# A change to a kernel

A Trainium2 kernel in raw Bass. Each change is traced through the code before it is run; then its result is given, and at the end why.

## The inputs

The reference program's inputs, by name, type and shape:

~~~text
x: float32 [4, 512, 256]
ctx_1024: float32 [4, 512, 256]
g_xattn: float32 [1]
g_ffn: float32 [1]
L0_xattn_Wq: float32 [256, 256]
L0_xattn_bq: float32 [256]
L0_xattn_Wk: float32 [256, 256]
L0_xattn_bk: float32 [256]
L0_xattn_Wv: float32 [256, 256]
L0_xattn_bv: float32 [256]
L0_xattn_Wf: float32 [16, 64]
L0_xattn_bf: float32 [64]
L0_xattn_Wo: float32 [256, 256]
L0_xattn_bo: float32 [256]
L0_ffn_index_b: int32 [512]
L0_ffn_index_t: int32 [512]
L0_ffn_sw1: float32 [128, 256]
L0_ffn_sb1: float32 [128]
L0_ffn_sw2: float32 [128, 256]
L0_ffn_sb2: float32 [128]
L0_ffn_sw3: float32 [256, 128]
L0_ffn_sb3: float32 [256]
L0_ffn_s_ln_g: float32 [128]
L0_ffn_s_ln_b: float32 [128]
L0_ffn_sg_w: float32 [1, 256]
L0_ffn_sg_b: float32 [1]
L0_ffn_eg_w: float32 [8, 256]
L0_ffn_eg_b: float32 [8]
L0_ffn_exp_bias: float32 [8]
L0_ffn_ew1: float32 [8, 128, 256]
L0_ffn_eb1: float32 [8, 128]
L0_ffn_ew2: float32 [8, 128, 256]
L0_ffn_eb2: float32 [8, 128]
L0_ffn_ew3: float32 [8, 256, 128]
L0_ffn_eb3: float32 [8, 256]
L0_ffn_sel_ln_g: float32 [128]
L0_ffn_sel_ln_b: float32 [128]
~~~

## The kernel

This version passes the check below. Parts that the changes do not touch are left out, as marked.

~~~python
from contextlib import ExitStack
import concourse.bass as bass
from concourse import mybir
P = 128
F32 = mybir.dt.float32
F32R = mybir.dt.float32r
BF16 = mybir.dt.bfloat16
I32 = mybir.dt.int32
U32 = mybir.dt.uint32
ALU = mybir.AluOpType
ACT = mybir.ActivationFunctionType
AX_X = mybir.AxisListType.X
LN_EPS = 1e-5
ATT_EPS = 1e-8
def flamingo_block(nc, x, ctx_t, w_q, w_k, w_v, w_o, w_f_diag, rows_a, rows_b, cols, sw12, sw3, w_gate, ew, eb, index,
                   ident, part_mask, out):
    NB, S, D = 4, 512, x.shape[1]
    N = NB * S
    T = S // P
    KD = D // P
    HD, FD = 16, w_f_diag.shape[1] // 8
    PAIRS = D // (2 * HD)
    PG = PAIRS // KD
    H = sw3.shape[0]
    E = w_gate.shape[1] - 1
    EP = E // 2
    MT = index.shape[2]
    M = MT * P
    EC = ew.shape[1]
# ... lines 30 to 34 left out
    scratch_x1 = nc.dram_tensor("scratch_x1", (N, D), F32).ap()
# ... lines 36 to 40 left out
    with ExitStack() as ctx:
        def sb(name, shape, dt=F32):
            return ctx.enter_context(nc.sbuf_tensor(name, shape, dt))
        def sb_split(name, shape):
            return sb(name + "_hi", shape, F32R), sb(name + "_lo", shape, F32R)
        def sem(name):
            return ctx.enter_context(nc.semaphore(name))
        wq2, wk2, wv2, wo2 = (sb_split(n, [P, KD, D]) for n in ("wq", "wk", "wv", "wo"))
        wf2 = sb_split("wf", [P, 8 * FD])
        sw12_2 = sb_split("sw12s", [P, KD, 2 * H])
        sw3_2 = sb_split("sw3s", [P, D])
        ew2 = sb_split("ews", [P, EC, 512])
# ... lines 53 to 56 left out
        wg_sb = sb("wg_sb", [P, KD, E + 1])
# ... lines 58 to 60 left out
        ones3 = sb("ones3", [P, P], BF16)
        bias3 = sb("bias3", [P, 2 * H + D], BF16)
        eb3p = sb("eb3p", [3 * E, 512], BF16)
        eb_st = sb("eb_st", [3 * E, 512])
# ... lines 65 to 70 stand in the diff
        ctx_sb = sb("ctx_sb", [P, KD, S])
        ctx2 = sb_split("ctx", [P, KD, S])
        kT2 = sb_split("kT", [P, KD, S])
        vv = sb("vv", [P, T, D])
        x_cur = sb("x_cur", [P, T, D])
        nm_cur = sb("nm_cur", [P, T])
        rs_cur = sb("rs_cur", [P, T])
        xn = sb("xn", [P, T, D])
        xnT2 = sb_split("xnT", [P, KD, S])
        qT2 = sb_split("qT", [P, KD, S])
        full = sb("full", [P, KD, S])
# ... lines 82 to 103 left out
        ve3 = sb("ve3", [P, T])
        nm3 = sb("nm3", [P, T])
        rs3 = sb("rs3", [P, T])
        xg, shg = (qf[:, 2 * n:2 * n + 2, :].rearrange("p a n -> p (a n)").rearrange("p (t d) -> p t d", t=MT)
# ... lines 108 to 114 stand in the diff
        sgm, hum, hzm, znm = (vv[:, n, :].rearrange("p (i h) -> p i h", i=2) for n in range(4))
        zfm = kf_sum[:, S:S + 2 * P].rearrange("p (i q) -> p i q", i=2)
        zTm2 = tuple(a[:, 1, :].rearrange("p (i q) -> p i q", q=P) for a in aT2)
        idx_i = sb("idx_i", [P, 2, MT], I32)
        idf = sb("idf", [P, 8, MT])
        gidx = sb("gidx", [P, MT], U32)
# ... lines 121 to 126 left out
        lg = sb("lg", [P, MT, E + 1])
        sc = sb("sc", [P, MT, E + 1])
        sx = sb("sx", [P, MT, E])
        rank_w = sb("rank_w", [P, MT, E])
        eq = sb("eq", [P, MT, E])
# ... lines 132 to 137 stand in the diff
        swt = sb("swt", [P, 2, MT])
        cw = sb("cw", [P, 2, MT])
        ohT = sb("ohT", [3 * E, MT, P], BF16)
        stm = sb("stm", [P, MT, 6])
        mvm = sb("mvm", [P, MT, 2])
        vem = sb("vem", [P, MT])
        nmm = sb("nmm", [P, MT])
# ... lines 145 to 150 stand in the diff
        def quarters(b):
            return b[:].rearrange("p (t d) -> p t d", t=4)
        in_wk, in_ctx_a, in_ctx_b, in_ctx, in_pm, in_wv, in_x0, in_x, in_cols, in_rows, in_id, in_wq, in_wf, in_wo, in_ffn, in_moe, in_wg, in_idx, in_ew = (
            sem(n) for n in ("in_wk", "in_ctx_a", "in_ctx_b", "in_ctx", "in_pm", "in_wv", "in_x0", "in_x", "in_cols", "in_rows", "in_id", "in_wq",
                             "in_wf", "in_wo", "in_ffn", "in_moe", "in_wg", "in_idx", "in_ew"))
        x1_stored, sh_stored, out_stored, xg_in, shg_in, scattered = (
            sem(n) for n in ("x1_stored", "sh_stored", "out_stored", "xg_in", "shg_in", "scattered"))
        consts_ready, tanh_ready, tbo_ready, bf_consts, parts = (
            sem(n) for n in ("consts_ready", "tanh_ready", "tbo_ready", "bf_consts", "parts"))
        st1_ready, mv1_ready, ve_ready = (sem(n) for n in ("st1_ready", "mv1_ready", "ve_ready"))
        x_cur_in, cur_ready, held, pool_held, act_held = (
            sem(n) for n in ("x_cur_in", "cur_ready", "held", "pool_held", "act_held"))
        (w_hi, w_lo, ctx0_hi, ctx_hi, ctx_ready, ew_hi, ew_lo, kT_hi, kT_ready, xnT_hi, xnT_ready, qT_hi, qT_ready,
         aT_hi, aT_ready) = (
            sem(n) for n in ("w_hi", "w_lo", "ctx0_hi", "ctx_hi", "ctx_ready", "ew_hi", "ew_lo", "kT_hi", "kT_ready",
                             "xnT_hi", "xnT_ready", "qT_hi", "qT_ready", "aT_hi", "aT_ready"))
        pe_k, pe_v, pe_xt, pe_q, pe_kf, pe_qf, pe_kv, pe_kvt, pe_den, pe_num, pe_wo = (
            sem(n) for n in ("pe_k", "pe_v", "pe_xt", "pe_q", "pe_kf", "pe_qf", "pe_kv", "pe_kvt", "pe_den", "pe_num", "pe_wo"))
        (xn_ready, xb_ready, v_ready, kf_added, kf_ready, kfs_part, kfs_ready, qf_ready, kvs_ready, kvd_zero, kvd_ready,
         den_ready, rden_ready, at_ready, x1_ready) = (
            sem(n) for n in ("xn_ready", "xb_ready", "v_ready", "kf_added", "kf_ready", "kfs_part", "kfs_ready",
                             "qf_ready", "kvs_ready", "kvd_zero", "kvd_ready", "den_ready", "rden_ready", "at_ready",
                             "x1_ready"))
        st2_ready, mv2_ready = (sem(n) for n in ("st2_ready", "mv2_ready"))
        pe_h, pe_zt, pe_y = (sem(n) for n in ("pe_h", "pe_zt", "pe_y"))
        (sg_ready, hu_ready, hz_ready, st3_ready, mv3_ready, ve3_ready, rs3_ready,
         zn_ready, z_hi, zT_ready, sh_ready, yo_ready) = (
            sem(n) for n in ("sg_ready", "hu_ready", "hz_ready", "st3_ready",
                             "mv3_ready", "ve3_ready", "rs3_ready", "zn_ready", "z_hi", "zT_ready", "sh_ready",
                             "yo_ready"))
# ... lines 181 to 193 stand in the diff
                             "pe_ztm", "zm_hi", "zTm_ready", "pe_ym", "y_part", "base_ready", "fin_ready"))
        block = ctx.enter_context(nc.Block())
        def row(a, n):
            return rows_sb[:, a:a + n]
# ... lines 198 to 203 left out
        def bcl(a, n):
            return a.unsqueeze(2).to_broadcast([P, a.shape[1], n])
# ... lines 206 to 213 left out
        def _(sp):
# ... lines 215 to 217 left out
            for k in range(KD):
                sp.dma_start(ctx_sb[:, k, :], ctx_v[:, k, 0:S]).then_inc((in_ctx_a, in_ctx_b)[k], 16)
            sp.dma_start(xs[:, 0:T, :], xv[:, 0:T, :]).then_inc(in_x0, 16)
            for n in range(1, 4):
                src = (w_v, w_q, w_f_diag)[n - 1]
                sp.dma_start(SPLITS[n][0], src if n == 3 else by_k(src)).then_inc(SPLITS[n][2], 16)
# ... lines 224 to 228 left out
            for n in range(3):
                sp.dma_start(eb_st[n * E:n * E + E, :], eb).then_inc(in_moe, 16)
            sp.dma_start(xs[:, T:NB * T, :], xv[:, T:NB * T, :]).then_inc(in_x, 16)
# ... lines 232 to 234 left out
            def load_cur(b):
                sp.dma_start(x_cur[:], xs[:, bass.ds(b * T, T), :]).then_inc(x_cur_in, 16)
            def load_batch(b):
                sp.wait_ge(ctx_ready, b + 1)
                sp.dma_start(ctx_sb[:], ctx_v[:, :, bass.ds(b * S, S)]).then_inc(in_ctx, 16)
                sp.wait_ge(ew_lo, ECB * b)
                sp.dma_start(ew_st[:], ew[:, bass.ds(b * ECB, ECB), :]).then_inc(in_ew, 16)
            def store_x1(b):
                sp.wait_ge(x1_ready, 2 * b + 2)
                sp.dma_start(s1[:, bass.ds(b * T, T), :], x1[:, bass.ds(b * T, T), :]).then_inc(x1_stored, 16)
# ... lines 245 to 258 left out
            with sp.Fori(0, NB) as b:
                sp.wait_ge(sh_ready, 2 * b + 4)
                sp.dma_start(s2[:, bass.ds(b * T, T), :], sh).then_inc(sh_stored, 16)
                sp.wait_ge(yo_ready, 2 * b + 4)
                sp.dma_start(o[:, bass.ds(b * T, T), :], yo).then_inc(out_stored, 16)
            sp.wait_ge(scattered, 16 * MT)
        @block.tensor
        def _(pe):
            def mm3(dst, lhs, rhs, start, stop):
                pe.matmul(dst, lhs[0], rhs[0], start=start, stop=False)
                pe.matmul(dst, lhs[1], rhs[0], start=False, stop=False)
                return pe.matmul(dst, lhs[0], rhs[1], start=False, stop=stop)
            def cut(pair, *at):
                return tuple(a[at] for a in pair)
            ALL = slice(None)
            def tok(t):
                return slice(t * P, (t + 1) * P)
            def transposes(src, dst, k, done):
                for t in range(T):
                    last = pe.transpose(dst[:, t * P:(t + 1) * P], src[:, t, k * P:(k + 1) * P], ident_sb[:])
# ... lines 279 to 285 left out
            def out_proj(b, dsts):
                pe.wait_ge(aT_ready, 2 * b + 2)
                for n, dst in enumerate(dsts):
                    for t in (2 * n, 2 * n + 1):
                        for k in range(KD):
                            last = mm3(halves(dst)[:, t % 2, :], cut(aT2, ALL, k, tok(t)), cut(wo2, ALL, k),
# ... lines 292 to 303 left out
            def attention(b, first):
# ... lines 305 to 308 left out
                for k in range(KD):
                    if first:
                        pe.wait_ge(ctx_ready, k + 1)
                    for m in range(KD):
                        last = mm3(bank[6 + m][:], cut(wk2, ALL, k, tok(m)), cut(ctx2, ALL, k), k == 0, k == KD - 1)
# ... lines 314 to 317 left out
                for n in range(2):
                    if not first:
                        pe.wait_ge(xnT_hi, 2 * b + 1 + n)
                    for t in (2 * n, 2 * n + 1):
                        for k in range(KD):
                            last = mm3(halves(bank[n])[:, t % 2, :], cut(ctx2, ALL, k, tok(t)), cut(wv2, ALL, k),
# ... lines 324 to 335 left out
                for m in range(KD):
                    pe.wait_ge(kT_hi, 2 * b + 1 + m)
                    for k in range(KD):
                        last = mm3(bank[6 + m][:], cut(wq2, ALL, k, tok(m)), cut(xnT2, ALL, k), k == 0, k == KD - 1)
# ... lines 340 to 368 left out
                for c in range(KD):
                    for g in range(PG):
                        p = PG * c + g
                        last = pe.matmul(quarters(bank[6])[32 * g:32 * g + 32, KD + c, :], ones_sb[:],
                                         kf_sum[:, P * p:P * (p + 1)], start=True, stop=True)
                last.then_inc(pe_kv, 1)
                query_features(b, 6)
                pe.wait_ge(kvs_ready, b + 1)
                for n in range(2 * KD):
                    last = pe.transpose(quarters(bank[6])[:, n, :], kvs[:, n, :], ident_sb[:])
                last.then_inc(pe_kvt, 1)
# ... lines 380 to 384 left out
                for n in (1, 0):
                    for c in range(KD):
                        if n:
                            pe.wait_ge(qf_ready, 8 * b + 6 + 2 * c)
                        for g in range(PG):
                            last = pe.matmul(bank[2 + 2 * c + n][32 * g:32 * g + 32, :], kvd[:, KD * n + c, g, :],
                                             qf[:, PG * c + g, :], start=True, stop=True)
                        last.then_inc(pe_den if n else pe_num, 1)
# ... lines 393 to 398 left out
            def ffn_up(b, n):
                for t in (2 * n, 2 * n + 1):
                    dst = halves(bank[6 + n])[:, t % 2, :]
                    bias(dst, R_SB)
                    for k in range(KD):
                        last = mm3(dst, cut(xnT2, ALL, k, tok(t)), cut(sw12_2, ALL, k), False, k == KD - 1)
                last.then_inc(pe_h, 1)
# ... lines 406 to 410 left out
            def z_t(b):
                pe.wait_ge(zn_ready, 4 * b + 4)
                for t in range(T):
                    last = pe.transpose(bank[4][:, t * P:(t + 1) * P], zn[:, t, :], ident_sb[:])
                last.then_inc(pe_zt, 1)
            def ffn_down(b):
                pe.wait_ge(zT_ready, b + 1)
                pe.wait_ge(x1_ready, 2 * NB)
                for n in range(2):
                    pe.wait_ge(sh_ready, 2 * b + 1 + n)
                    pe.wait_ge(yo_ready, 2 * b + 1 + n)
                    for t in (2 * n, 2 * n + 1):
                        dst = halves(bank[2 + n])[:, t % 2, :]
                        bias(dst, R_SB + 2 * H)
                        last = mm3(dst, cut(zT2, ALL, tok(t)), cut(sw3_2, ALL), False, True)
                    last.then_inc(pe_y, 1)
# ... lines 427 to 435 left out
            with pe.Fori(1, NB - 1) as b:
# ... lines 437 to 439 left out
                ffn_down(b - 1)
            z_t(NB - 2)
            ffn_down(NB - 2)
            pe.wait_ge(xgn_ready, 1)
# ... lines 444 to 450 stand in the diff
                for k in range(KD):
                    last = pe.matmul(bank[7][:, t * (E + 1):(t + 1) * (E + 1)], full[:, k, t * P:(t + 1) * P],
# ... lines 453 to 464 stand in the diff
                    pe.wait_ge(ebs_ready, t)
                pe.matmul(bank[7][:], ohT[:, t, :], eb3p[:], start=True, stop=True).then_inc(pe_eb, 1)
            def z_expert_t(t):
                pe.wait_ge(znm_ready, t + 1)
                if t:
                    pe.wait_ge(zm_hi, t)
# ... lines 471 to 473 left out
            def expert_down(t):
                pe.wait_ge(zTm_ready, t + 1)
                for j in range(EP):
                    u = EP * t + j
                    if down_before[u] is not None:
                        before, jb = down_before[u] // EP, down_before[u] % EP
                        if jb < 2:
                            pe.wait_ge(y_pick, 4 * before + 2 * jb + 2)
                        else:
                            pe.wait_ge(y_part, 4 * before + 2 * jb - 2)
                    elif t and j == 0:
                        pe.wait_ge(h_pick, 4 * MT)
                        pe.wait_ge(h_part, 4 * MT)
                    mm3(down_bank[u][:], cut(zTm2, ALL, t % 2), cut(ew2, ALL, KD * EP + j), True, True)\
                        .then_inc(pe_ym, 1)
# ... lines 489 to 492 left out
            for j in range(2):
                expert_up(0, j)
            pe.wait_ge(oh3_ready, 1)
            bank7_bf = bank[7][:].bitcast(BF16)
            for t in range(MT):
# ... lines 498 to 513 stand in the diff
            z_expert_t(0)
            for t in range(MT):
                if t + 2 < MT:
                    for j in range(EP):
                        expert_up(t + 2, j)
                expert_down(t)
        @block.scalar
        def _(act):
            act.sem_inc(sh_ready, 2)
            act.sem_inc(sh_stored, 16)
            def weight_hi(n):
                st, w, s_, v = SPLITS[n]
                act.wait_ge(s_, v)
                act.activation(w[0][:], st, ACT.Copy).then_inc(w_hi, 1)
            def split_evac(dst, m, src, hi_sem, b=None):
                kw = {} if b is None else {"bias": b}
                f = ACT.Copy if b is None else ACT.Identity
                act.activation(dst[0][:, m, :], src[:], f, **kw)
                act.activation(full[:, m, :], src[:], f, **kw).then_inc(hi_sem, 1)
            weight_hi(0)
            for k in range(KD):
                act.wait_ge((in_ctx_a, in_ctx_b)[k], 16)
                act.activation(ctx2[0][:, k, :], ctx_sb[:, k, :], ACT.Copy).then_inc(ctx0_hi, 1)
            for n in range(1, 4):
                weight_hi(n)
            def rows_evac(n, low_taken, total, src=(bank[0], bank[1])):
                for k in range(KD):
                    act.wait_ge(pe_xt, 2 * n + 1 + k)
                    act.wait_ge(low_taken, total + k)
                    split_evac(xnT2, k, src[k], xnT_hi)
# ... lines 544 to 549 left out
            def output_hi(b, v_total):
                act.wait_ge(pe_v, v_total)
                act.sem_inc(act_held, 1)
                for c in range(KD):
                    act.wait_ge(at_ready, 2 * b + 1 + c)
                    act.activation(aT2[0][:, c, :], at[:, c, :], ACT.Copy).then_inc(aT_hi, 1)
            def expert_hi(b):
                act.wait_ge(in_ew, 16 * b + 16)
                act.sem_inc(act_held, 1)
                for n in range(ECB):
                    act.activation(ew2[0][:, b * ECB + n, :], ew_st[:, n, :], ACT.Copy).then_inc(ew_hi, 1)
            def attention(b, first):
# ... lines 562 to 572 stand in the diff
                for m in range(KD):
                    act.wait_ge(pe_q, 2 * b + 1 + m)
                    if first:
                        act.wait_ge(xnT_ready, 1 + m)
# ... lines 577 to 583 left out
                for p in range(PAIRS):
                    if p == 2:
                        expert_hi(b)
                    if p == 6:
                        act.wait_ge(pe_kv, b + 1)
                        act.activation(kvs[:], quarters(bank[6]), ACT.Copy).then_inc(kvs_ready, 1)
# ... lines 590 to 602 left out
            def rows_hi(n):
                for k in range(KD):
                    act.wait_ge(pe_xt, 2 * n + 1 + k)
                    act.activation(xnT2[0][:, k, :], bank[k][:], ACT.Copy).then_inc(xnT_hi, 1)
            def gate_sigmoid(b, n, first=False):
# ... lines 608 to 610 left out
                act.activation(sg[:, 2 * n:2 * n + 2, :], halves(bank[6 + n])[:, :, 0:H], ACT.Sigmoid).then_inc(sg_ready, 1)
            def z_evac(b):
                act.wait_ge(pe_zt, b + 1)
                act.activation(z_full, bank[4][:], ACT.Identity, bias=col(C_SB), scale=col(C_SG))
                act.activation(zT2[0], bank[4][:], ACT.Identity, bias=col(C_SB), scale=col(C_SG)).then_inc(z_hi, 1)
            def shared_evac(b):
                for n in range(2):
                    act.wait_ge(pe_y, 2 * b + 1 + n)
                    act.wait_ge(sh_stored, 16 * b + 16)
                    act.activation(sh[:, 2 * n:2 * n + 2, :], halves(bank[2 + n]), ACT.Copy).then_inc(sh_ready, 1)
# ... lines 621 to 626 left out
            with act.Fori(1, NB - 1) as b:
                rows_hi(b + (NB + 1))
                z_evac(b - 1)
                gate_sigmoid(b + 1, 0)
                gate_sigmoid(b + 1, 1)
                shared_evac(b - 1)
# ... lines 633 to 639 stand in the diff
            act.wait_ge(gate_added, 1)
            act.activation(sc[:], lg[:], ACT.Sigmoid).then_inc(sc_ready, 1)
            act.wait_ge(pe_oht, 1)
            act.activation(ohT[:], bank[7][:].bitcast(BF16)[0:3 * E, 0:MT * P].rearrange("p (t q) -> p t q", t=MT),
                           ACT.Copy).then_inc(ohT_ready, 1)
# ... lines 645 to 666 stand in the diff
            def expert_z(t):
                act.wait_ge(pe_ztm, t + 1)
                if t >= 2:
                    act.wait_ge(zTm_ready, t - 1)
                    act.wait_ge(pe_ym, EP * (t - 1))
# ... lines 672 to 682 stand in the diff
            for t in range(1, MT):
                expert_gate(t)
                if t + 1 < MT:
                    pick_hidden(t + 1)
# ... lines 687 to 690 left out
        def _(dve):
            def low(dst, whole, hi, done):
                return dve.tensor_tensor(dst, whole, hi.bitcast(F32), ALU.subtract).then_inc(done, 1)
            def stats(src, st, mv, n, st_sem, mv_sem, total, by_register):
                for t in range(n):
                    last = dve.bn_stats(st[:, t, :], src(t))
                last.then_inc(st_sem, 1)
                aggregate(st, mv, n, st_sem, mv_sem, total, total, by_register)
            def aggregate(st, mv, n, st_sem, mv_sem, st_total, mv_total, by_register):
# ... lines 700 to 702 left out
                for t in range(n):
                    last = dve.bn_aggr(mv[:, t, :], st[:, t, :])
                last.then_inc(mv_sem, 1)
# ... lines 706 to 717 left out
            def bf16_parts(whole, dst, m1, m2, count):
                for n, m in enumerate((m1, m2)):
                    dve.tensor_copy(dst, whole).then_inc(parts, 1)
                    dve.wait_ge(parts, count + 2 * n + 1)
                    dve.scalar_tensor_tensor(whole, dst, m, whole, ALU.mult, ALU.add).then_inc(parts, 1)
                    dve.wait_ge(parts, count + 2 * n + 2)
                dve.tensor_copy(dst, whole).then_inc(parts, 1)
            dve.sem_inc(yo_ready, 2)
# ... lines 726 to 731 left out
            def link(sem_, ins):
                step[0] += 1
                ins.then_inc(sem_, 1)
# ... lines 735 to 752 left out
            dve.wait_ge(tanh_ready, 1)
            dve.tensor_scalar(tbo[:], row(R_BO, D), tanh_g[:, 0:1], None, ALU.mult).then_inc(tbo_ready, 1)
# ... lines 755 to 793 left out
            def attention(b, first):
# ... lines 795 to 817 left out
                src = bank[6][:].rearrange("p (n g d) -> p (n g) d", n=2 * KD, g=PG)
                dst = kvd[:].rearrange("p n g d -> p (n g) d")
                for a in range(2):
                    dve.tensor_copy(dst[64 * a:64 * a + 64, :, HD * a:HD * a + HD],
                                    src[64 * a:64 * a + 64, :, HD * a:HD * a + HD]).then_inc(kvd_ready, 1)
                if first:
                    index_rows()
                for c in range(KD):
# ... lines 826 to 829 left out
                    dve.tensor_tensor(at[:, c, :], bank[2 + 2 * c][:], at[:, c, :], ALU.mult).then_inc(at_ready, 1)
# ... lines 831 to 845 left out
            def swiglu_stats(b):
# ... lines 847 to 849 left out
                dve.tensor_scalar(ve3[:], mv3[:, :, 1], LN_EPS, None, ALU.add).then_inc(ve3_ready, 1)
                dve.tensor_scalar(nm3[:], mv3[:, :, 0], -1.0, None, ALU.mult).then_inc(ve3_ready, 1)
# ... lines 852 to 863 left out
            def shared_out(b):
                for n in range(2):
                    dve.wait_ge(sh_ready, 2 * b + 3 + n)
                    dve.wait_ge(out_stored, 16 * b + 16)
                    dve.scalar_tensor_tensor(yo[:, 2 * n:2 * n + 2, :], halves(bank[2 + n]), tanh_g[:, 1:2],
                                             x1[:, bass.ds(b * T + 2 * n, 2), :], ALU.mult, ALU.add).then_inc(yo_ready, 1)
# ... lines 870 to 875 left out
            with dve.Fori(1, NB - 1) as b:
# ... lines 877 to 880 left out
                shared_out(b - 1)
            step[0] = 0
            dve.wait_ge(xg_in, 16 * MT)
            for t in range(MT):
                last = dve.bn_stats(stg[:, t, :], xg[:, t, :])
            link(dve_g, last)
            for t in range(MT):
                last = dve.bn_aggr(mvg[:, t, :], stg[:, t, :])
            link(dve_g, last)
            link(dve_g, dve.tensor_scalar(veg[:], mvg[:, :, 1], LN_EPS, None, ALU.add))
            link(dve_g, dve.tensor_scalar(nmg[:], mvg[:, :, 0], -1.0, None, ALU.mult))
            swiglu_stats(NB - 1)
            dve.wait_ge(rsg_ready, 1)
            for t in range(MT):
                last = dve.tensor_scalar(xgn[:, t, :], xg[:, t, :], nmg[:, t:t + 1], rsg[:, t:t + 1], ALU.add, ALU.mult)
# ... lines 896 to 901 stand in the diff
            dve.wait_ge(pe_gate, 1)
            dve.tensor_tensor(lg[:], bank[7][:, 0:MT * (E + 1)].rearrange("p (t e) -> p t e", t=MT),
                              bc(row2(R_GB, E + 1), MT), ALU.add).then_inc(gate_added, 1)
            step[0] = 0
            dve.wait_ge(sc_ready, 1)
            dve.wait_ge(rank_ready, E)
            link(route_step, dve.tensor_tensor(sx[:], sc[:, :, 0:E], bc(row2(R_XB, E), MT), ALU.add))
            link(route_step, dve.reduce_max(mx[:], sx[:], AX_X))
            link(route_step, dve.tensor_tensor(eq[:], sx[:], bcl(mx[:], E), ALU.is_equal))
            link(route_step, dve.tensor_tensor(eq[:], eq[:], rank_w[:], ALU.mult))
            link(route_step, dve.reduce_max(m2[:], eq[:], AX_X))
            dve.tensor_tensor(oh[:], eq[:], bcl(m2[:], E), ALU.is_equal).then_inc(oh_ready, 1)
            dve.wait_ge(oh_ready, 1)
            for r in range(3):
                last = dve.tensor_copy(oh3[:, :, r, :], oh[:])
            last.then_inc(oh3_ready, 1)
# ... lines 918 to 952 stand in the diff
                link(dve_m, dve.tensor_tensor(hzm[:, i, :], even[:, H:2 * H], hum[:, i, :], ALU.mult))
                link(dve_m, dve.bn_stats(stm[:, t, :], hzm[:, i, :]))
                link(dve_m, dve.bn_aggr(mvm[:, t, :], stm[:, t, :]))
                dve.tensor_scalar(vem[:, t:t + 1], mvm[:, t, 1:2], LN_EPS, None, ALU.add).then_inc(ve_m_ready, 1)
                link(dve_m, dve.tensor_scalar(nmm[:, t:t + 1], mvm[:, t, 0:1], -1.0, None, ALU.mult))
            def expert_norm(t):
                i = t % 2
                dve.wait_ge(rsm_ready, t + 1)
                if t >= 2:
# ... lines 962 to 980 stand in the diff
        def _(pool):
            pool.dma_start(idx_i[:], index).then_inc(in_idx, 16)
            pool.dma_start(cols_sb[:], cols).then_inc(in_cols, 16)
            pool.dma_start(ident_sb[:], ident).then_inc(in_id, 16)
            pool.dma_start(pm_sb[:], part_mask).then_inc(in_pm, 16)
            def norm_prepare(n):
                pool.wait_ge(ve_ready, 2 * n + 2)
                pool.sem_inc(pool_held, 1)
                rows = bass.ds(n * T, T)
                pool.tensor_tensor(rs_cur[:], ve[:, rows], neg_half[:, 0:T], ALU.pow).then_inc(cur_ready, 1)
                pool.tensor_tensor(nm_cur[:], nm[:, rows], ones_sb[:, 0:T], ALU.mult).then_inc(cur_ready, 1)
            def norm_rows(n, src):
                pool.wait_ge(cur_ready, 2 * n + 2)
                if src is x_cur:
# ... lines 995 to 997 left out
                for t in range(T):
                    pool.tensor_scalar(xn[:, t, :], src[:, t, :], nm_cur[:, t:t + 1], rs_cur[:, t:t + 1],
                                       ALU.add, ALU.mult).then_inc(xn_ready, 1)
                pool.wait_ge(xn_ready, 4 * n + 4)
                pool.sem_inc(pool_held, 1)
            def low(pair, m, b, hi_sem, done):
                pool.wait_ge(hi_sem, 2 * b + 1 + m)
                pool.tensor_tensor(pair[1][:, m, :], full[:, m, :], pair[0][:, m, :].bitcast(F32), ALU.subtract)\
                    .then_inc(done, 1)
            def attention(b, first):
# ... lines 1008 to 1011 left out
                else:
# ... lines 1013 to 1015 left out
                    pool.tensor_scalar(ctx2[0][:], ctx_sb[:], 1.0, 0.0, ALU.mult, ALU.add).then_inc(ctx_hi, 1)
                    pool.wait_ge(ctx_hi, b)
                    pool.tensor_tensor(ctx2[1][:], ctx_sb[:], ctx2[0][:].bitcast(F32), ALU.subtract).then_inc(ctx_ready, 1)
                order = ((kT2, kT_hi, kT_ready), (xnT2, xnT_hi, xnT_ready))
                rows = bass.ds(b * T, T)
                for pair, hi_sem, done in (*(order if first else order[::-1]), (qT2, qT_hi, qT_ready)):
                    if first and pair is qT2:
                        pool.wait_ge(tbo_ready, 1)
                        pool.tensor_tensor(xs[:, rows, :], xs[:, rows, :], bc(tbo[:], T), ALU.add).then_inc(xb_ready, 1)
                    for m in range(KD):
                        low(pair, m, b, hi_sem, done)
                if not first:
                    pool.tensor_tensor(xs[:, rows, :], xs[:, rows, :], bc(tbo[:], T), ALU.add).then_inc(xb_ready, 1)
                    norm_prepare(b + 1)
                pool.wait_ge(kf_ready, 8 * b + 4)
                pool.tensor_tensor(kf_sum[:], kf[:, 0, :], kf[:, 1, :], ALU.add).then_inc(kfs_part, 1)
                for t in (2, 3):
                    pool.wait_ge(kfs_part, 2 * b + t - 1)
                    pool.wait_ge(kf_ready, 8 * b + 2 * t + 2)
                    pool.tensor_tensor(kf_sum[:], kf_sum[:], kf[:, t, :], ALU.add)\
# ... lines 1036 to 1046 left out
                pool.wait_ge(z_hi, b + 1)
                pool.tensor_tensor(zT2[1], z_full, zT2[0].bitcast(F32), ALU.subtract).then_inc(zT_ready, 1)
            def norm(n):
                norm_prepare(n)
                norm_rows(n, x_cur)
# ... lines 1052 to 1071 stand in the diff
            pool.wait_ge(dve_g, 3)
            pool.tensor_tensor(rsg[:], veg[:], neg_half[:, 0:MT], ALU.pow).then_inc(rsg_ready, 1)
            rs3_pow(3)
            z_low(3)
            def expert_scale(t):
                pool.wait_ge(ve_m_ready, t + 1)
                pool.tensor_tensor(rsm[:, t:t + 1], vem[:, t:t + 1], neg_half[:, 0:1], ALU.pow).then_inc(rsm_ready, 1)
            def z_expert_low(t):
                pool.wait_ge(zm_hi, t + 1)
                pool.tensor_tensor(zTm2[1][:, t % 2, :], zfm[:, t % 2, :], zTm2[0][:, t % 2, :].bitcast(F32),
                                   ALU.subtract).then_inc(zTm_ready, 1)
            def half(t, part, picked, two, done):
                rows = part[t % 2]
                pool.wait_ge(picked, 4 * t + 4)
                pool.tensor_tensor(rows[:, 0:2, :], rows[:, 0:2, :], rows[:, 2:4, :], ALU.add).then_inc(two, 1)
                pool.wait_ge(two, t + 1)
                pool.tensor_tensor(rows[:, 0, :], rows[:, 0, :], rows[:, 1, :], ALU.add).then_inc(done, 1)
            def half_hidden(t):
                half(t, part_h, h_pick, h_two, h_half)
            def half_down(t):
                half(t, part_y, y_pick, y_two, y_half)
            def base_rows(t):
                if t == 0:
                    pool.wait_ge(cw_ready, 1)
                    pool.wait_ge(shg_in, 16 * MT)
                pool.tensor_scalar(base[:, t, :], shg[:, t, :], cw[:, 1, t:t + 1], 0.0, ALU.mult, ALU.add)\
                    .then_inc(base_step, 1)
                pool.wait_ge(base_step, t + 1)
                pool.tensor_tensor(base[:, t, :], base[:, t, :], xg[:, t, :], ALU.add).then_inc(base_ready, 1)
            def scatter(t):
                pool.wait_ge(fin_ready, t + 1)
                if t == 0:
                    pool.wait_ge(out_stored, 16 * NB + 16)
                pool.indirect_dma_start(out, bass.IndirectOffsetOnAxis(ap=sidx[:, t:t + 1], axis=0), fin[:, t, :], None,
                                        bounds_check=N - 1, oob_is_err=False).then_inc(scattered, 16)
            def gather_shared(t):
                pool.indirect_dma_start(shg[:, t, :], None, scratch_sh, bass.IndirectOffsetOnAxis(ap=gidx[:, t:t + 1], axis=0))\
# ... lines 1109 to 1113 left out
            expert_scale(0)
            half_hidden(1)
            z_expert_low(0)
            gather_shared(2)
# ... lines 1118 to 1138 stand in the diff
def kernel(**inputs):
    import numpy as np
    import concourse.bacc as bacc
    from concourse.bass_utils import run_bass_kernel_spmd as run
    a = {k.replace("L0_xattn_", "").replace("L0_ffn_", ""): np.asarray(v) for k, v in inputs.items()}
    f32 = np.float32
    NB, S, D = a["x"].shape
    HD, FD = a["Wf"].shape
    E, H = a["eb1"].shape
# ... lines 1148 to 1153 left out
    cols = np.stack([a["bq"][:P], a["bq"][P:], a["bk"][:P], a["bk"][P:], np.tile(a["bf"], 2), a["s_ln_g"],
                     a["s_ln_b"], a["sel_ln_g"], a["sel_ln_b"]], axis=1)
    up = np.concatenate([a["ew1"], a["ew2"]], axis=1).transpose(2, 0, 1).reshape(2, P, E // 2, 4 * H)
    up = up.transpose(1, 0, 2, 3).reshape(P, E, 4 * H)
    down = a["ew3"].transpose(2, 0, 1).reshape(P, E // 2, 2 * D)
    part = np.arange(P)
    part_mask = np.stack([part < 3, -1 * (part >= 1), -1 * (part >= 2), -1 * (part >= E), -1 * (part >= 2 * E)],
                         axis=1).astype(f32)
# ... lines 1162 to 1182 left out
~~~

## The check

Each version is built for the chip and then run in the instruction-level simulator with its race detector on. The run must end, and the outputs must be finite and agree with the reference within bounds. A version can fail by a data race, a semaphore race, a deadlock, NaN or inf, wrong values, a read of memory that it has not written, or a refusal by the build. The simulator fills memory that was never written with NaN and refuses most reads of bytes that still belong to an earlier tile.

## Change 1, to the kernel above

~~~diff
--- before.py
+++ after.py
@@ -65,6 +65,7 @@
         neg_half = sb("neg_half", [P, 16])
         att_eps = sb("att_eps", [P, 1])
         tanh_g = sb("tanh_g", [P, 2])
+        table = sb("table", [P, 1])
         tbo = sb("tbo", [P, D])
         xs = sb("xs", [P, NB * T, D])
         x1 = xs
@@ -108,7 +109,7 @@
                    for n in range(2))
         ebs = qf[:, 4:8, :]
         xgn, base, fin = xs[:, 0:4, :], xs[:, 4:8, :], xs[:, 8:12, :]
-        acc_h, acc_y = xs[:, 12:16, :], ctx_sb[:].rearrange("p k (n d) -> p (k n) d", d=D)
+        acc_h, acc_y = (a[:].rearrange("p k (n d) -> p (k n) d", d=D) for a in (full, ctx_sb))
         part_h = (x_cur[:], at[:].rearrange("p k (n d) -> p (k n) d", d=D))
         part_y = (xn[:], ew_st[:, 0:2, :].rearrange("p k (n d) -> p (k n) d", d=D))
         xgT2 = kT2
@@ -132,6 +133,7 @@
         mx = sb("mx", [P, MT])
         m2 = sb("m2", [P, MT])
         oh = sb("oh", [P, MT, E])
+        ohc = sb("ohc", [P, MT, E])
         oh3 = sb("oh3", [P, MT, 3, E], BF16)
         top = sb("top", [P, MT])
         dif = sb("dif", [P, MT])
@@ -145,6 +147,7 @@
         rsm = sb("rsm", [P, MT])
         bank = [ctx.enter_context(nc.psum_tensor(f"bank{i}", [P, 512], F32)) for i in range(8)]
         down_bank = [bank[n] for n in (5, 6, 7, 5, 6, 7, 5, 6, 0, 1, 2, 3, 5, 6, 7, 0)]
+        up_bank = [[bank[n] for n in (0, 1, 5, 6)]] + [bank[0:4]] * 3
         down_before = [max((v for v in range(u) if down_bank[v] is down_bank[u]), default=None) for u in range(16)]
         def halves(b):
             return b[:].rearrange("p (t d) -> p t d", t=2)
@@ -181,13 +184,13 @@
         idx_step, idx_ready, dve_g, rsg_ready, xgn_ready, pe_xgt, xgT_hi, xgT_ready, pe_gate, gate_added, sc_ready = (
             sem(n) for n in ("idx_step", "idx_ready", "dve_g", "rsg_ready", "xgn_ready", "pe_xgt", "xgT_hi", "xgT_ready",
                              "pe_gate", "gate_added", "sc_ready"))
-        rank_ready, route_step, dif_ready, swt_ready, oh_ready, oh3_ready, pe_oht, ohT_ready, pe_eb, ebs_ready = (
+        rank_ready, route_step, dif_ready, swt_ready, oh_ready, oh3_ready, pe_oht, ohT_ready, pe_eb, ebs_ready, ohc_ready = (
             sem(n) for n in ("rank_ready", "route_step", "dif_ready", "swt_ready", "oh_ready", "oh3_ready", "pe_oht",
-                             "ohT_ready", "pe_eb", "ebs_ready"))
+                             "ohT_ready", "pe_eb", "ebs_ready", "ohc_ready"))
         cw_ready, base_step = sem("cw_ready"), sem("base_step")
-        (h_pick, h_two, h_half, y_pick, y_two, y_half, f_step) = (
-            sem(n) for n in ("h_pick", "h_two", "h_half", "y_pick", "y_two", "y_half", "f_step"))
-        h_sum, y_sum = sem("h_sum"), sem("y_sum")
+        (h_pick, h_two, h_half, y_pick, y_two, y_half) = (
+            sem(n) for n in ("h_pick", "h_two", "h_half", "y_pick", "y_two", "y_half"))
+        h_sum, y_sum, xg_full = sem("h_sum"), sem("y_sum"), sem("xg_full")
         (pe_hm, h_part, hs_ready, sgm_ready, dve_m, ve_m_ready, rsm_ready, znm_ready, pe_ztm, zm_hi, zTm_ready,
          pe_ym, y_part, base_ready, fin_ready) = (
             sem(n) for n in ("pe_hm", "h_part", "hs_ready", "sgm_ready", "dve_m", "ve_m_ready", "rsm_ready", "znm_ready",
@@ -444,7 +447,7 @@
             for k in range(KD):
                 transposes(xgn, bank[k], k, pe_xgt)
             z_t(NB - 1)
-            pe.wait_ge(xgT_hi, KD)
+            pe.wait_ge(xg_full, KD)
             pe.wait_ge(in_wg, 16)
             pe.wait_ge(hz_ready, 2 * NB)
             for t in range(MT):
@@ -453,12 +456,14 @@
                                      wg_sb[:, k, :], start=(k == 0), stop=(k == KD - 1))
             last.then_inc(pe_gate, 1)
             def expert_up(t, j):
-                if t and j < 2:
+                if t == 1 and j >= 2:
+                    pe.wait_ge(yo_ready, 2 * NB + 1 + j - 2)
+                elif t and j < 2:
                     pe.wait_ge(h_pick, 4 * (t - 1) + 2 * j + 2)
                 elif t:
                     pe.wait_ge(h_part, 4 * (t - 1) + 2 * j - 2)
                 for k in range(KD):
-                    last = mm3(bank[j][:], cut(xgT2, ALL, k, tok(t)), cut(ew2, ALL, k * EP + j), k == 0, k == KD - 1)
+                    last = mm3(up_bank[t][j][:], cut(xgT2, ALL, k, tok(t)), cut(ew2, ALL, k * EP + j), k == 0, k == KD - 1)
                 last.then_inc(pe_hm, 1)
             def expert_bias(t):
                 if t:
@@ -498,16 +503,16 @@
                 last = pe.transpose(bank7_bf[0:3 * E, t * P:(t + 1) * P], oh3[:, t, :, :].rearrange("p r e -> p (r e)"),
                                     ident_bf[:])
             last.then_inc(pe_oht, 1)
-            ffn_down(NB - 1)
+            expert_up(0, 2)
             pe.wait_ge(parts, 10)
             pe.wait_ge(ohT_ready, 1)
             expert_bias(0)
-            for j in range(2, EP):
-                pe.wait_ge(yo_ready, 2 * NB + 1 + j - 2)
-                expert_up(0, j)
-                expert_bias(j - 1)
+            expert_up(0, 3)
+            expert_bias(1)
+            ffn_down(NB - 1)
+            expert_bias(2)
             expert_up(1, 0)
-            expert_bias(MT - 1)
+            expert_bias(3)
             for j in range(1, EP):
                 expert_up(1, j)
             pe.wait_ge(ebs_ready, MT)
@@ -562,11 +567,13 @@
                 if first:
                     act.wait_ge(in_rows, 16)
                     act.activation(tanh_g[:], row(R_GX, 2), ACT.Tanh).then_inc(tanh_ready, 1)
+                    act.wait_ge(tanh_ready, 1)
                     act.wait_ge(in_cols, 16)
                     keys_evac(b, first)
                     rows_evac(0, kT_ready, 1, (bank[4], bank[5]))
                     for n in range(4, 7):
                         weight_hi(n)
+                    act.activation(table[:], tanh_g[:, 0:1], ACT.Sigmoid)
                 else:
                     keys_evac(b, first)
                     output_hi(b - 1, 2 * b + 2)
@@ -633,7 +640,8 @@
             z_evac(NB - 2)
             for k in range(KD):
                 act.wait_ge(pe_xgt, k + 1)
-                act.activation(full[:, k, :], bank[k][:], ACT.Copy)
+                act.activation(full[:, k, :], bank[k][:], ACT.Copy).then_inc(xg_full, 1)
+            for k in range(KD):
                 act.activation(xgT2[0][:, k, :], bank[k][:], ACT.Copy).then_inc(xgT_hi, 1)
             shared_evac(NB - 2)
             z_evac(NB - 1)
@@ -645,22 +653,24 @@
             act.wait_ge(dif_ready, 1)
             act.activation(swt[:, 0, :], dif[:], ACT.Sigmoid).then_inc(swt_ready, 1)
             act.activation(swt[:, 1, :], dif[:], ACT.Sigmoid, scale=-1.0).then_inc(swt_ready, 1)
-            shared_evac(NB - 1)
-            def pick(t, banks, made, dst, free, done):
-                if t >= 2:
+            def pick(t, j, banks, made, dst, w, free, done):
+                if t >= 2 and j == 0:
                     act.wait_ge(free, t - 1)
+                act.wait_ge(made, EP * t + j + 1)
+                for par in range(2):
+                    act.activation(dst[t % 2][:, 2 * j + par, :], halves(banks[j])[:, par, :], ACT.Copy,
+                                   scale=w[:, t, 2 * j + par:2 * j + par + 1]).then_inc(done, 1)
+            def pick_hidden(t):
                 for j in range(2):
-                    act.wait_ge(made, EP * t + j + 1)
-                    for par in range(2):
-                        act.activation(dst[t % 2][:, 2 * j + par, :], halves(banks(j))[:, par, :], ACT.Copy,
-                                       scale=oh[:, t, 2 * j + par:2 * j + par + 1]).then_inc(done, 1)
-            def pick_hidden(t):
-                pick(t, lambda j: bank[j], pe_hm, part_h, hs_ready, h_pick)
+                    pick(t, j, up_bank[t], pe_hm, part_h, oh, hs_ready, h_pick)
             def pick_down(t):
-                pick(t, lambda j: down_bank[EP * t + j], pe_ym, part_y, fin_ready, y_pick)
+                for j in range(2):
+                    pick(t, j, down_bank[EP * t:EP * t + EP], pe_ym, part_y, ohc, fin_ready, y_pick)
             def expert_bias(t):
                 act.wait_ge(pe_eb, t + 1)
-                act.activation(ebs[:, t, :], bank[7][:], ACT.Copy).then_inc(ebs_ready, 1)
+                act.activation(ebs[:, t, 0:2 * H], bank[7][:, 0:2 * H], ACT.Copy)
+                act.activation(ebs[:, t, 2 * H:2 * H + D], bank[7][:, 2 * H:2 * H + D], ACT.Copy, scale=cw[:, 0, t:t + 1])\
+                   .then_inc(ebs_ready, 1)
             def expert_gate(t):
                 act.wait_ge(hs_ready, t + 1)
                 act.activation(sgm[:, t % 2, :], acc_h[:, 2 * (t % 2), 0:H], ACT.Sigmoid).then_inc(sgm_ready, 1)
@@ -672,11 +682,15 @@
                 act.activation(zfm[:, t % 2, :], bank[4][:, 0:P], ACT.Identity, bias=col(C_EB), scale=col(C_EG))
                 act.activation(zTm2[0][:, t % 2, :], bank[4][:, 0:P], ACT.Identity, bias=col(C_EB), scale=col(C_EG))\
                    .then_inc(zm_hi, 1)
+            act.wait_ge(oh_ready, 1)
+            pick(0, 0, up_bank[0], pe_hm, part_h, oh, None, h_pick)
+            act.wait_ge(cw_ready, 1)
             expert_bias(0)
-            act.wait_ge(oh_ready, 1)
-            pick_hidden(0)
-            for t in range(1, MT):
-                expert_bias(t)
+            pick(0, 1, up_bank[0], pe_hm, part_h, oh, None, h_pick)
+            expert_bias(1)
+            shared_evac(NB - 1)
+            expert_bias(2)
+            expert_bias(3)
             expert_gate(0)
             pick_hidden(1)
             expert_z(0)
@@ -896,6 +910,7 @@
             last.then_inc(xgn_ready, 1)
             swiglu_norm(NB - 1, False)
             for k in range(KD):
+                dve.wait_ge(xg_full, k + 1)
                 dve.wait_ge(xgT_hi, k + 1)
                 low(xgT2[1][:, k, :], full[:, k, :], xgT2[0][:, k, :], xgT_ready)
             shared_out(NB - 2)
@@ -918,35 +933,38 @@
             link(route_step, dve.tensor_tensor(sx[:], sc[:, :, 0:E], oh[:], ALU.mult))
             link(route_step, dve.reduce_sum(top[:], sx[:], AX_X))
             dve.tensor_tensor(dif[:], top[:], sc[:, :, E], ALU.subtract).then_inc(dif_ready, 1)
-            shared_out(NB - 1)
             dve.wait_ge(swt_ready, 2)
             dve.tensor_scalar(cw[:], swt[:], tanh_g[:, 1:2], None, ALU.mult).then_inc(cw_ready, 1)
-            def select(t, banks, made, start, acc, done, rest, rest_half, total_sem):
+            dve.wait_ge(cw_ready, 1)
+            dve.tensor_tensor(ohc[:], oh[:], bcl(cw[:, 0, :], E), ALU.mult).then_inc(ohc_ready, 1)
+            dve.wait_ge(ohc_ready, 1)
+            def select(t, banks, made, w, starts, acc, done, rest, rest_half, total_sem, between, dst):
                 for j in (2, 3):
                     dve.wait_ge(made, EP * t + j + 1)
                     for par in range(2):
-                        src, slot = halves(banks(j))[:, par, :], acc[:, 2 * (t % 2) + par, :]
-                        w = oh[:, t, 2 * j + par:2 * j + par + 1]
+                        src, slot = halves(banks[j])[:, par, :], acc[:, 2 * (t % 2) + par, :]
+                        share = w[:, t, 2 * j + par:2 * j + par + 1]
                         if j == 3:
                             dve.wait_ge(done, 4 * t + par + 1)
-                            ins = dve.scalar_tensor_tensor(slot, src, w, slot, ALU.mult, ALU.add)
-                        elif par:
-                            ins = dve.tensor_scalar(slot, src, w, None, ALU.mult)
+                            ins = dve.scalar_tensor_tensor(slot, src, share, slot, ALU.mult, ALU.add)
+                        elif starts[par] is None:
+                            ins = dve.tensor_scalar(slot, src, share, None, ALU.mult)
                         else:
-                            ins = dve.scalar_tensor_tensor(slot, src, w, start, ALU.mult, ALU.add)
+                            ins = dve.scalar_tensor_tensor(slot, src, share, starts[par], ALU.mult, ALU.add)
                         ins.then_inc(done, 1)
+                between()
                 dve.wait_ge(done, 4 * t + 4)
                 even, odd = acc[:, 2 * (t % 2), :], acc[:, 2 * (t % 2) + 1, :]
                 dve.tensor_tensor(odd, even, odd, ALU.add).then_inc(total_sem, 1)
                 dve.wait_ge(total_sem, t + 1)
                 dve.wait_ge(rest_half, t + 1)
-                return dve.tensor_tensor(even, odd, rest[t % 2][:, 0, :], ALU.add)
+                return dve.tensor_tensor(dst, odd, rest[t % 2][:, 0, :], ALU.add)
             step[0] = 0
             def expert_hidden(t):
                 i, even = t % 2, acc_h[:, 2 * (t % 2), :]
                 dve.wait_ge(ebs_ready, t + 1)
-                select(t, lambda j: bank[j], pe_hm, ebs[:, t, 0:2 * H], acc_h, h_part, part_h, h_half, h_sum)\
-                    .then_inc(hs_ready, 1)
+                select(t, up_bank[t], pe_hm, oh, (ebs[:, t, 0:2 * H], None), acc_h, h_part, part_h, h_half, h_sum,
+                       lambda: None, even).then_inc(hs_ready, 1)
                 dve.wait_ge(hs_ready, t + 1)
                 dve.wait_ge(sgm_ready, t + 1)
                 link(dve_m, dve.tensor_tensor(hum[:, i, :], even[:, 0:H], sgm[:, i, :], ALU.mult))
@@ -962,19 +980,21 @@
                     dve.wait_ge(pe_ztm, t - 1)
                 dve.tensor_scalar(znm[:, i, :], hzm[:, i, :], nmm[:, t:t + 1], rsm[:, t:t + 1], ALU.add, ALU.mult)\
                    .then_inc(znm_ready, 1)
-            def combine(t):
-                select(t, lambda j: down_bank[EP * t + j], pe_ym, ebs[:, t, 2 * H:2 * H + D], acc_y, y_part,
-                       part_y, y_half, y_sum).then_inc(f_step, 1)
-                dve.wait_ge(f_step, t + 1)
+            def z_expert_low(t):
+                dve.wait_ge(zm_hi, t + 1)
+                low(zTm2[1][:, t % 2, :], zfm[:, t % 2, :], zTm2[0][:, t % 2, :], zTm_ready)
+            def combine(t, between=lambda: None):
                 dve.wait_ge(base_ready, t + 1)
-                dve.scalar_tensor_tensor(fin[:, t, :], acc_y[:, 2 * (t % 2), :], cw[:, 0, t:t + 1], base[:, t, :],
-                                         ALU.mult, ALU.add).then_inc(fin_ready, 1)
+                select(t, down_bank[EP * t:EP * t + EP], pe_ym, ohc, (base[:, t, :], ebs[:, t, 2 * H:2 * H + D]), acc_y,
+                       y_part, part_y, y_half, y_sum, between, fin[:, t, :]).then_inc(fin_ready, 1)
             for t in range(MT):
                 expert_hidden(t)
+                if t == 0:
+                    shared_out(NB - 1)
                 if t == 2:
                     combine(0)
                 expert_norm(t)
-            combine(1)
+            combine(1, lambda: z_expert_low(MT - 1))
             combine(MT - 2)
             combine(MT - 1)
         @block.gpsimd
@@ -1052,20 +1072,24 @@
             def rows_low(n):
                 for m in range(KD):
                     low(xnT2, m, n, xnT_hi, xnT_ready)
+            def gather_x1(t):
+                pool.indirect_dma_start(xg[:, t, :], None, scratch_x1, bass.IndirectOffsetOnAxis(ap=gidx[:, t:t + 1], axis=0))\
+                    .then_inc(xg_in, 16)
             rows_low(NB)
             norm(NB + 1)
             rows_low(NB + 1)
             rs3_pow(0)
             norm(NB + 2)
             norm_prepare(NB + 3)
+            pool.wait_ge(x1_stored, 16 * NB)
+            pool.wait_ge(idx_ready, 1)
+            gather_x1(0)
+            gather_x1(1)
             z_low(0)
             rs3_pow(1)
             norm_rows(NB + 3, x_cur)
-            pool.wait_ge(x1_stored, 16 * NB)
-            pool.wait_ge(idx_ready, 1)
-            for t in range(MT):
-                pool.indirect_dma_start(xg[:, t, :], None, scratch_x1, bass.IndirectOffsetOnAxis(ap=gidx[:, t:t + 1], axis=0))\
-                    .then_inc(xg_in, 16)
+            gather_x1(2)
+            gather_x1(3)
             z_low(1)
             rs3_pow(2)
             z_low(2)
@@ -1118,21 +1142,19 @@
             gather_shared(3)
             expert_scale(1)
             half_hidden(2)
+            z_expert_low(1)
             base_rows(0)
-            z_expert_low(1)
             half_down(0)
             expert_scale(2)
+            base_rows(1)
             half_hidden(3)
-            base_rows(1)
+            base_rows(2)
+            base_rows(3)
             z_expert_low(2)
+            scatter(0)
             expert_scale(3)
-            half_down(1)
-            base_rows(2)
-            z_expert_low(3)
-            half_down(2)
-            base_rows(3)
-            scatter(0)
-            half_down(3)
+            for t in range(1, MT):
+                half_down(t)
             for t in range(1, MT):
                 scatter(t)
             pool.wait_ge(scattered, 16 * MT)
~~~

### Trace

1. Hunks in order.
- `table` [P,1] added.
- `acc_h` moves from `xs[:, 12:16]` to a view of `full`.
- `ohc`, `up_bank` (tile 0 uses banks 0,1,5,6), semaphores `ohc_ready` and `xg_full` added; `f_step` removed.
- PE: the gate waits `xg_full`; `expert_up` gets a `yo_ready` wait at t=1, j≥2; `ffn_down(3)` moves after `expert_up(0,3)`.
- ACT: a dummy Sigmoid into `table`; the `full` and `xgT2[0]` copies are split into two loops; `pick` is per j; `expert_bias` is split and scaled by `cw`; `shared_evac(3)` moves later.
- DVE: added `xg_full` wait; `ohc` written; `select` generalised; `shared_out(3)` moves after `expert_hidden(0)`; `combine` writes `fin` directly; `z_expert_low(3)` moves from Pool.
- Pool: gathers of `xg` move earlier; tail reordered.

Sizes: D=256, KD=2, H=128, E=8, EP=4, MT=4, NB=4.

2. `table`. It reads `tanh_g[:, 0:1]` after `act.wait_ge(tanh_ready, 1)`, met by ACT's own Tanh. One writer, no reader. Closed by that wait.

3. `full` and `xg_full`. The PE gate reads `full[:, k]` after `xg_full`≥2. DVE `low` waits both `xg_full` and `xgT_hi` at k+1, so both inputs are complete. The expert matmuls read `xgT2`; their wait lies in lines 489 to 492, left out.

4. `acc_h` in `full`. The view is [P,4,256]. First write: `expert_hidden(0)` on DVE. The PE gate read finished before it, since DVE passed `pe_gate`≥1. The DVE `low` read precedes many linked waits. Pool's `low` reads of `full` precede `rsg_ready`, which DVE waited for. Is `z_full` or `zn` an alias of `full`? Those definitions are in lines 82 to 103, left out. `z_low(3)` must then finish before the first `acc_h` write. `expert_hidden(0)` waits only `ebs_ready`≥1 and `pe_hm`≥3. `ffn_down(3)`, which waits `zT_ready`≥4, now comes after those on PE, so this chain no longer passes through `zT_ready`. Whether that matters rests on the unseen alias; it stays open.

5. Banks 5 and 6 for tile 0. Bank 6 was last read by `gate_sigmoid` and the DVE `hz` step; PE waited `hz_ready`≥8 before the gate matmuls. Bank 5's printed earlier uses are in attention, long before. Later overwrite: `down_bank[0]`=5 in `expert_down(0)`, after `zTm_ready`≥1. That follows `znm_ready`, which follows DVE `select(0)` with `h_part`≥4. Ordered by that chain.

6. PE order and deadlock. The sequence is up(0,0), up(0,1), oht, up(0,2), bias0, up(0,3), bias1, ffn_down(3), bias2, up(1,0), bias3, up(1,1), up(1,2), up(1,3).
- bias1 waits `ebs_ready`≥1. ACT: pick(0,0) needs `pe_hm`≥1; `cw_ready` comes from DVE after `swt_ready`, with no blocker now; bias0 needs `pe_eb`≥1. Met.
- ffn_down(3) waits `sh_ready`≥7,8 and `yo_ready`≥7,8. Both start at 2 and b=0..2 add 6, giving 8, all earlier.
- bias2 waits `ebs_ready`≥2, from ACT bias1. ACT `shared_evac(3)` needs `pe_y` 7,8, issued before bias2.
- up(1,2) waits `yo_ready`≥9, up(1,3) ≥10, from `shared_out(3)` after `expert_hidden(0)`.
- `expert_hidden(0)` needs `h_half`≥1 (Pool, after `h_pick`≥4) and `sgm_ready`≥1. ACT reaches `expert_gate(0)` after bias3, which needs `pe_eb`≥4. PE bias3 follows up(1,0), waiting `h_pick`≥2, and precedes up(1,2). No cycle.
- Pool lines 1109 to 1113 before `expert_scale(0)` are left out. If they wait `sh_stored` for b=3, SP needs `sh_ready`≥10 and, for b=2, `yo_ready`≥8. Both come without DVE's later work.

7. Banks 2 and 3. ACT reads them in `shared_evac(3)`, DVE in `shared_out(3)` after `sh_ready`≥9,10, PE overwrites after `yo_ready`≥9,10. The Trainium skill's page "PSUM — Partial Sum Buffer" says even two readers collide on a bank; these waits serialise all three. For t=2, j=2: `h_part`≥6, DVE's read of bank 2 for t=1. Correct.

8. `yo`, `sh`, `x1` in the delayed `shared_out(3)`. It reads `x1[:, 12:16]`, previously shared with `acc_h`; the move to `full` removes that clash. `xgn`, `base`, `fin` use rows 0 to 11, whose `shared_out(0..2)` came earlier. Does `yo` or `sh` alias a buffer now written sooner? `part_h[0]`=`x_cur` is now written by pick(0,0) before `shared_evac(3)`. `ebs`=`qf[:, 4:8]` is written by bias0 and bias1 before it. If `sh` lay there it would clash; the definitions are left out.

9. `cw` and `ohc`. ACT waits `cw_ready`≥1 before `expert_bias(0)` scales by `cw`. DVE waits on `ohc_ready` itself. ACT `pick_down(0)` reads `ohc` without waiting `ohc_ready`. Chain: `pe_ym`≥1, `zTm_ready`, `zm_hi`, `pe_ztm`, `znm_ready`, set by DVE after its `ohc_ready` wait. Transitively ordered. In the split `expert_bias` only the second ACTIVATE increments; that page gives ScalarE's queue as strict FIFO, so the first has issued ahead of it.

10. Values. fin = Σ ohc·y + base + cw0·eb3, equal to cw0·(y+eb3)+base. Even slot starts from `base`, odd from scaled `ebs`. `ebs_ready`≥t+1 was waited in `expert_hidden(t)`. Each instruction has one PSUM input. `acc_y` reuse at t=2: the final read of `odd` for t=0 increments `fin_ready`, which DVE does not wait on. The t=0 `even` read is covered by `y_sum`; `odd` is rewritten in combine(2) after `pe_ym` waits and many later DVE self-waits. For t=1 to t=3, combine(2)'s waits intervene. The old code read `odd` under `f_step`, which it did wait on; now only in-order DVE completion covers it.

11. `zTm_ready` with two producers. Pool gives 1,2,3; DVE gives 4 after `zm_hi`≥4. ACT `expert_z(3)` waits `zTm_ready`≥2 and `pe_ym`≥8, and `pe_ztm`≥4. Can DVE's increment overtake Pool's third? DVE runs it inside combine(1) after `base_ready`≥2 and `expert_norm(3)`, which needs `rsm_ready`≥4. Pool issues `expert_scale(3)` after `z_expert_low(2)`. The page "GPSIMD Engine Reference" says cores run ahead without a barrier, but completion needs all eight cores, each working in order. So the third increment precedes `rsm_ready`=4. Deadlock: `zm_hi`≥4 needs `pe_ym`≥8, which combine(1) has already waited for; `pe_ztm`=4 needs `z_expert_t(3)`, whose PE position is left out. combine(1) finished its `y_part` increments first, so PE is not blocked by them.

12. Pool tail. half_hidden(3) precedes base_rows(2,3). scatter(0) waits `fin_ready`≥1 from combine(0), needing `base_ready`≥1 and `y_half`≥1, both earlier on Pool. `out_stored`≥80 needs `yo_ready`≥10, earlier. half_down(0) precedes expert_scale(2), as before; DVE combine(0) precedes expert_norm(2). half_down(1..3) need only `y_pick`. pick_down(2) waits `fin_ready`≥1, pick_down(3) ≥2, which frees `part_y`.

13. Early gathers. `xg`=`qf[:, 0:2]`, written after `x1_stored`≥64, which follows all attention reads of `qf`. `gidx` follows `idx_ready`. They now precede `z_low(0)` and `norm_rows(7)`, safe unless FFN scratch aliases `qf[:, 0:2]`; that is left out. DVE waits the full 64.

14. Forecast. No printed line gives a certain fault; the wait counts close and no cycle forms. Possible faults rank as: a data race through unseen aliases (`acc_h` in `full`, early gathers, early `ebs`), then the `odd` reuse, then the two-producer `zTm_ready`. The riskiest printed access is PE overwriting banks 2 and 3, closed by `pe.wait_ge(yo_ready, 2 * NB + 1 + j - 2)`. A pass is expected.

Verdict before the run: it passes the check (chance of passing: 62 in 100).

### Result

The version passed the check.

## Why change 1 passed

A near version failed with a data race:

~~~text
RaceCondition: Single-core race (core 0)
WRITE(xs) without proper synchronization with prior op READ(xs) which is DVE instruction #351, but this WRITE is only synchronized with DVE instructions through #350.
Prior Instruction I-2223 : DVE TensorScalarPtr wait:S[out_stored]>=64 out=[dt.float32@kf_set+3584:[[4096, 128], [1, 512]]] in=[dt.float32@bank3_set:[[512, 128], [1, 512]], dt.float32@tanh_g_set+1:[[2, 128], [1, 1]], dt.float32@xs_set+3584:[[4096, 128], [1, 512]]] op0=AluOpType.mult reverse0=False op1=AluOpType.add reverse1=False apply_transpose=False is_tensor_scalar_addr=False is_scalar_tensor_tensor=True is_tensor_tensor_scan=False negate_second_output=False  update:S[yo_ready]++1
[cut]
~~~

From that version to this one:

~~~diff
--- before.py
+++ after.py
@@ -110,5 +110,5 @@
         ebs = qf[:, 4:8, :]
         xgn, base, fin = xs[:, 0:4, :], xs[:, 4:8, :], xs[:, 8:12, :]
-        acc_h, acc_y = xs[:, 12:16, :], ctx_sb[:].rearrange("p k (n d) -> p (k n) d", d=D)
+        acc_h, acc_y = (a[:].rearrange("p k (n d) -> p (k n) d", d=D) for a in (full, ctx_sb))
         part_h = (x_cur[:], at[:].rearrange("p k (n d) -> p (k n) d", d=D))
         part_y = (xn[:], ew_st[:, 0:2, :].rearrange("p k (n d) -> p (k n) d", d=D))
~~~

The weakest place was the delayed `shared_out(NB - 1)`, now issued after `expert_hidden(0)`. It reads `x1` rows 12 to 15, and `x1 = xs`. The old `acc_h` was `xs[:, 12:16, :]`, the same bytes.

The message names the read: `xs_set+3584` is row 14 (14 × 256), with `bank3` and `out_stored`>=64 (16·3+16), so b=3, n=1. The writer is cut off. It is likely `select` in `expert_hidden(1)` at j=2, writing slot 2, which is row 14. That write waits `pe_hm`≥7, from `expert_up(1, 2)`, which waits only `yo_ready`≥9, the n=0 increment. This fits "only synchronized with DVE instructions through #350".

The rule comes from the message: a write must be synchronized with an earlier read of the same bytes, here by a semaphore chain, even on one engine (the message cuts off the writer, but every printed write of `acc_h` is on DVE). By the code, the near version also overwrites rows 12 and 13 in `expert_hidden(0)` before `shared_out` reads them, which would give wrong values.

In the kernel before the change, `shared_out(NB - 1)` came first, and `expert_up(0, 2)` and `expert_up(0, 3)` waited `yo_ready`≥9 and ≥10, ordering those reads before the `acc_h` writes. Here `acc_h, acc_y = (... for a in (full, ctx_sb))` removes the overlap. The printed readers of `full` finish earlier: the gate matmuls through `pe_gate`, the DVE `low` through later self-waits, and Pool's `low` ahead of `rsg_ready`.

On a chip. No chip run of this version is shown, and a pass in the simulator leaves that open.

The trace in hindsight. Step 8 decided it: it saw that the delayed `shared_out(3)` reads `x1[:, 12:16]` and that moving `acc_h` to `full` removes the clash. Step 14 named banks 2 and 3 as the riskiest access instead; the near run points to `xs`. Two steps are false in part. Step 13 says the gathers now precede `z_low(0)` and `norm_rows(7)`; only `gather_x1(0)` and `gather_x1(1)` do, and the other two still follow them. Step 10 says only in-order DVE completion covers the last read of `odd`; for t=0 a semaphore chain also covers it, since `scatter(0)` waits `fin_ready`≥1 before `expert_scale(3)` raises `rsm_ready` to 4, which DVE waits for in `expert_norm(3)` ahead of `combine(2)`.

Steps 3, 4, 6, 8, 11 and 13 rested on left-out lines. The message shows `yo` in `kf`, outside `x_cur`; the definition of `qf` is left out. The pass settles, for the simulator only, the alias doubts on `full`, `sh`, the early gathers and `ebs`, the reuse of `odd`, and the two producers of `zTm_ready`.

To carry over. When a change delays an instruction past later work, list every view that shares the bytes it reads. For each write into those views, check that the write comes after the read and that its semaphore chain covers the last increment of the delayed read.
